# A change to a kernel

A Trainium2 kernel in raw Bass. Each change is traced through the code before it is run; then its result is given, and at the end why.

## The inputs

From the reference program:

~~~python
kernel_name = 'mk_conv_preact_d2_conv_nhwc64_r2_83c83b'
~~~

The reference program's inputs, by name, type and shape:

~~~text
x: float32 [32, 64, 32, 32]
L0_conv_qkv_w: float32 [64, 192]
L0_conv_qkv_b: float32 [192]
L0_conv_proj_w: float32 [64, 64]
L0_conv_proj_b: float32 [64]
L0_conv_meta_w1: float32 [2, 128]
L0_conv_meta_b1: float32 [128]
L0_conv_meta_w2: float32 [128, 4]
L0_conv_meta_b2: float32 [4]
L0_conv_tau: float32 [4]
L0_conv_ln1_g: float32 [64]
L0_conv_ln1_b: float32 [64]
L0_conv_ln2_g: float32 [64]
L0_conv_ln2_b: float32 [64]
L0_conv_ffn_w1: float32 [64, 256]
L0_conv_ffn_b1: float32 [256]
L0_conv_ffn_w2: float32 [256, 64]
L0_conv_ffn_b2: float32 [64]
L1_conv_conv_w: float32 [16, 64]
L1_conv_W1: float32 [448, 448]
L1_conv_b1: float32 [448]
L1_conv_W2: float32 [448, 448]
L1_conv_b2: float32 [448]
L1_conv_out_w: float32 [64, 7]
~~~

## The kernel

This version passes the check below. Parts that the changes do not touch are left out, as marked.

~~~python
from contextlib import ExitStack
import numpy as np
import concourse.bass as bass
from concourse import mybir
F32 = mybir.dt.float32
U32 = mybir.dt.uint32
ALU = mybir.AluOpType
ACT = mybir.ActivationFunctionType
X = mybir.AxisListType.X
B, C, H, W = 32, 64, 32, 32
PAIRS = B // 2
PIX = H * W
WS, SHIFT, HEADS = 8, 4, 4
DH = C // HEADS
TOK = WS * WS
UNITS = 2 * PAIRS
COLS = 512
# ... lines 18 to 20 left out
META = 128
NORM_FLOOR = 1e-18
HALVES = ((0, 64), (64, 128))
# ... lines 24 to 26 left out
TOP = 6
OC = C // 10 + 1
INDIM = TOP * C + TOK
MT = INDIM // 4
OUTDIM = TOK * OC
def after(eng, sem, count, limit=None):
    if isinstance(count, int):
        if limit is not None:
            count = min(count, limit)
        if count <= 0:
            return
    eng.wait_ge(sem, count)
def there(index, limit):
    return not isinstance(index, int) or 0 <= index < limit
def build(nc, x, qkv_w, proj_w, meta_w1, meta_b1, meta_w2, meta_b2, tau, ffn_w1, ffn_b1, ffn_w2,
          conv_w, mlp_w1, mlp_b1, mlp_w2, mlp_b2, out_w, c_vecs, c_consts, c_rel, c_mask, c_iota,
          rec_dram, bias_dram, out):
    with ExitStack() as whole:
        def sb(stack, name, shape, dt=F32):
            return stack.enter_context(nc.sbuf_tensor(name, shape, dt))
        def ps(stack, name, shape):
            return stack.enter_context(nc.psum_tensor(name, shape, F32))
        def sem(stack, name):
            return stack.enter_context(nc.semaphore(name))
        xs = sb(whole, "xs", [128, PAIRS, PIX])
        consts = sb(whole, "consts", [128, 3 * 128 + HEADS])
        ident, sum_head, sum_image = (consts[:, 128 * n:128 * (n + 1)] for n in range(3))
# ... lines 54 to 58 left out
        def group_norm(stage, tag, src, dst, arrive, copy_out=None):
            n = {k: sem(stage, f"{tag}_{k}") for k in
# ... lines 61 to 99 left out
            def scalar(eng, p, k):
                if there(p, PAIRS):
                    after(eng, n["centred"], p + 1)
                    after(eng, n["sqsum"], p - 1)
                    eng.activation(square[:, k], dst[:, p], ACT.Square).then_inc(n["square"], 1)
# ... lines 105 to 136 left out
        forward_in = sem(whole, "forward_in")
# ... lines 138 to 145 left out
        with ExitStack() as stage:
            consts_in = sem(stage, "consts_in")
            w_in = sem(stage, "w_in")
            zeroed = sem(stage, "zeroed")
            chain = sem(stage, "chain")
            hid_ps_ready = sem(stage, "hid_ps_ready")
            hid_ready = sem(stage, "hid_ready")
            bias_ps_ready = sem(stage, "bias_ps_ready")
            bias_rows_ready = sem(stage, "bias_rows_ready")
            bias_out = sem(stage, "bias_out")
            bias_in = sem(stage, "bias_in")
            bp_mean = sem(stage, "bp_mean")
            x_in = [sem(stage, f"x_in{k}") for k in range(2)]
# ... lines 159 to 167 left out
            hid = sb(stage, "hid", [META, COLS])
            bias_rows = sb(stage, "bias_rows", [HEADS, TOK * TOK // COLS, COLS])
            bias_q = sb(stage, "bias_q", [128, HEADS, TOK])
            hid_ps = ps(stage, "hid_ps", [128, COLS])
# ... lines 172 to 177 left out
            loads = [(vecs[:, :], c_vecs), (rel[:, :, :], c_rel), (mw1[:, :], meta_w1), (mb1[:, :], column(meta_b1)),
# ... lines 179 to 186 left out
            n1, gn_run, gn_v, gn_t, gn_a, gn_p, _ = group_norm(stage, "gn1", xs, xs, x_arrives)
            def bias_tensor(pe, i, k):
                if k == 0:
                    after(pe, hid_ready, i)
                    if isinstance(i, int):
                        pe.wait_ge(w_in, 16 * len(loads))
# ... lines 193 to 199 left out
            def bias_scalar(act, i, k):
                if k == 0:
                    if isinstance(i, int):
                        act.wait_ge(w_in, 16 * len(loads))
                    after(act, hid_ps_ready, i + 1)
                    after(act, bias_ps_ready, i)
                    act.activation(hid[:, :], hid_ps[:, :], ACT.Relu, bias=mb1[:, 0:1]).then_inc(hid_ready, 1)
                else:
                    after(act, bias_ps_ready, i + 1)
                    act.activation(bias_rows[:, i], bias_ps[0:HEADS, :], ACT.Identity,
                                   bias=mb2[:, 0:1]).then_inc(bias_rows_ready, 1)
            with nc.Block() as block:
                @block.sync
                def _(sp):
                    def load_pair(i, k):
                        after(sp, x_in[k], 32 * i)
                        for a, (lo, hi) in enumerate(HALVES):
                            sp.dma_start(xs[lo:hi, 2 * i + k], x_pairs[a, :, 2 * i + k]).then_inc(x_in[k], 16)
                    sp.dma_start(consts[:, :], c_consts).then_inc(consts_in, 16)
                    load_pair(0, 0)
                    load_pair(0, 1)
                    with sp.Fori(1, PAIRS // 2) as i:
                        load_pair(i, 0)
                        load_pair(i, 1)
                    sp.wait_ge(bias_rows_ready, CHUNKS)
                    sp.dma_start(bias_dram, bias_rows[:, :, :].rearrange("h n m -> h (n m)")).then_inc(bias_out, 16)
                    sp.wait_ge(bias_out, 16)
                    for lo, hi in HALVES:
                        sp.dma_start(bias_q[lo:hi], bias_dram.rearrange("h (q k) -> q h k", k=TOK)).then_inc(bias_in, 16)
                @block.scalar
                def _(act):
                    act.preload_act_table_set(EXP_LN)
                    act.wait_ge(zeroed, 1)
                    for dst, src in loads:
                        act.dma_start(dst, src).then_inc(w_in, 16)
                    act.wait_ge(chain, 4)
                    gn_run(act, gn_a, beside=bias_scalar)
                @block.gpsimd
                def _(pool):
                    pool.memset(wqkv[:, :, :], 0.0)
                    pool.memset(wp[:, :], 0.0).then_inc(zeroed, 1)
                    gn_run(pool, gn_p)
                @block.vector
                def _(dve):
                    links = [0]
                    def link(ins):
                        links[0] += 1
                        ins.then_inc(chain, 1)
                        dve.wait_ge(chain, links[0])
                    link(dve.memset(eps[:, 0:1], 1e-5))
                    link(dve.memset(eps[:, 1:2], NORM_FLOOR))
                    dve.wait_ge(consts_in, 16)
                    link(dve.tensor_scalar(mean_image, sum_image, 1.0 / C, None, ALU.mult))
                    link(dve.tensor_scalar(mean_group[:, :], sum_image, 1.0 / (C * H), None, ALU.mult))
                    gn_run(dve, gn_v)
                    dve.wait_ge(w_in, 16 * len(loads))
                    link(dve.tensor_scalar(tau_sb[:, :], tau_sb[:, :], 0.01, None, ALU.max))
                    link(dve.reciprocal(tau_sb[:, :], tau_sb[:, :]))
                    link(dve.tensor_tensor(head_scale[:, :], tau_sb[:, :], delta, ALU.mult))
                    link(dve.tensor_reduce(small[:, 0:1], pw[:, :], X, ALU.add))
                    link(dve.tensor_scalar(small[:, 1:2], small[:, 0:1], -1.0 / C, None, ALU.mult))
                    for lo, hi in HALVES:
                        link(dve.tensor_scalar(wp[lo:hi, lo:hi], pw[lo:hi, :], small[lo:hi, 1:2], None, ALU.add))
                    dve.wait_ge(bp_mean, 1)
                    link(dve.tensor_tensor(bp[:, :], proj_bias, bp_ps[:, 0:1], ALU.subtract))
                    dve.wait_ge(bias_in, 32)
                    for kind in range(4):
                        for w in range(2):
                            last = dve.tensor_tensor(
                                bias_tab[:, kind, w], bias_q[:, :, :],
                                mask[:, kind, w].unsqueeze(1).broadcast_to([128, HEADS, TOK]), ALU.add)
                    link(last)
                @block.tensor
                def _(pe):
                    pe.wait_ge(chain, 4)
                    gn_run(pe, gn_t, beside=bias_tensor)
                    pe.matmul(bp_ps[:, 0:1], mean_image, proj_bias, start=True, stop=True).then_inc(bp_mean, 1)
        xu = xs[:, :, :].rearrange("c p (j n) -> c (p j) n", j=2)
        def gather_pieces(j):
            for wi in range(2):
                r = 16 * j + WS * wi + SHIFT
                rows = [(r, 0, WS)] if r + WS <= H else [(r, 0, H - r), (0, H - r, WS)]
# ... lines 282 to 291 left out
        with ExitStack() as stage:
            s = {k: sem(stage, k) for k in (
# ... lines 294 to 318 left out
            zero = sem(stage, "zero")
            forward_zero = sem(stage, "forward_zero")
# ... lines 321 to 331 left out
            def tensor_slot(pe, u, j, q, g):
# ... lines 333 to 341 left out
                if there(n, DUOS):
# ... lines 343 to 357 left out
                    last.then_inc(s["mixed"], 1)
# ... lines 359 to 410 left out
            def scalar_slot(act, u, j, q, g):
# ... lines 412 to 418 left out
                if there(n, DUOS):
                    after(act, s["shifted"], n + 1)
                    t = sc[:, (4 * j + q - 1) % 8]
                    act.activation(t, t, ACT.Exp).then_inc(s["exped"], 1)
                if q == 0 and there(u - 2, UNITS):
                    after(act, s["mixed"], 4 * u - 4)
                    after(act, s["proj_ps"], u - 2)
                    act.activation(ob[:, :], o_ps[:, :], ACT.Identity, bias=bv).then_inc(s["heads_copied"], 1)
                if q == 0 and there(u + 1, UNITS):
                    after(act, s["q_norm_ps"], u + 2)
                    after(act, s["q_spread"], u + 1)
                    act.activation(rq[:, :], qn_ps[:, :], ACT.Ln, bias=eps[:, 1:2]).then_inc(s["q_ln"], 1)
                    after(act, s["k_norm_ps"], u + 2)
                    after(act, s["k_scaled"], u + 1)
                    act.activation(rk[:, :], kn_ps[:, :], ACT.Ln, bias=eps[:, 1:2]).then_inc(s["k_ln"], 1)
# ... lines 434 to 437 left out
                if q == 1 and there(u + 2, UNITS):
                    after(act, s["q_ps_ready"], u + 3)
                    after(act, s["q_spread"], u + 1)
                    act.activation(q_sb[j][:, :], qn_ps[:, :], ACT.Identity, bias=bq).then_inc(s["q_ready"], 1)
                    after(act, s["q_norm_ps"], u + 2)
                    act.activation(q_sq[:, :], qn_ps[:, :], ACT.Square, bias=bq).then_inc(s["q_sq_ready"], 1)
# ... lines 444 to 446 left out
                    act.activation(k_sb[j][:, :], kn_ps[:, :], ACT.Identity, bias=bk).then_inc(s["k_ready"], 1)
                if q == 2 and there(u - 2, UNITS):
# ... lines 449 to 452 left out
                    act.activation(cc[j][:, :], qn_ps[:, :], ACT.Identity, bias=bp[:, 0:1]).then_inc(s["centred"], 1)
# ... lines 454 to 456 left out
                if q == 3 and there(u - 2, UNITS):
                    after(act, s["var_ps_ready"], u - 1)
                    after(act, s["scaled"], u - 2)
                    act.activation(rs[:, :], vv_ps[:, :], ACT.Ln, bias=eps[:, 0:1]).then_inc(s["var_ln"], 1)
                    act.wait_ge(s["var_ln"], u - 1)
                    act.activation(rs[:, :], rs[:, :], ACT.Exp, scale=-0.5).then_inc(s["rstd_ready"], 1)
                if q == 3 and there(u + 1, UNITS):
                    after(act, s["xw_ready"], u + 3 if j == 1 else u + 2, UNITS)
                    act.activation(xu[:, u + 1], xw[1 - j][:, :], ACT.Identity, bias=b1).then_inc(s["xw_saved"], 1)
            def vector_slot(dve, u, j, q, g):
# ... lines 467 to 486 left out
                if there(n, DUOS):
                    after(dve, s["exped"], n + 1)
                    after(dve, s["row_recip"], n - 1)
                    dve.tensor_reduce(sm[:, (q - 1) % 2], sc[:, (4 * j + q - 1) % 8].rearrange("c w h k -> c (w h) k"),
                                      X, ALU.add).then_inc(s["row_sum"], 1)
# ... lines 492 to 547 left out
            with nc.Block() as block:
                @block.tensor
                def _(pe):
                    pe.wait_ge(zero, 2)
                    units(pe, tensor_slot)
                @block.scalar
                def _(act):
                    act.preload_act_table_set(EXP_LN)
                    act.wait_ge(zero, 2)
                    units(act, scalar_slot)
                @block.vector
                def _(dve):
                    dve.memset(qd[0][:, :, :, :], 0.0)
                    dve.memset(qd[1][:, :, :, :], 0.0).then_inc(zero, 1)
                    dve.wait_ge(zero, 2)
                    units(dve, vector_slot)
                @block.sync
                def _(sp):
                    sp.wait_ge(forward_zero, 1)
                    for dst, src in forward_loads:
                        sp.dma_start(dst, src).then_inc(forward_in, 16)
                @block.gpsimd
                def _(pool):
                    pool.memset(fw1[:, :, :, :], 0.0).then_inc(forward_zero, 1)
                    pool.memset(vd[0][:, :, :, :], 0.0)
                    pool.memset(vd[1][:, :, :, :], 0.0).then_inc(zero, 1)
                    units(pool, pool_slot)
        attention.close()
        x1 = sb(whole, "x1", [128, PAIRS, PIX])
        with ExitStack() as stage:
            s = {k: sem(stage, "f_" + k) for k in (
                "chain", "hid_ps", "gelu", "out_ps", "centred", "var_ps", "ln", "rstd", "normed",
                "update", "skipped", "b2_mean", "x_biased", "done")}
            FORWARD_LINKS = 4
            x_back = [sem(stage, f"x_back{k}") for k in range(2)]
# ... lines 583 to 593 left out
            def steps(eng, step):
# ... lines 595 to 599 left out
                with eng.Fori(2, UNITS // 4 - 1) as i:
# ... lines 601 to 603 left out
            def tensor_step(pe, u, k):
                if there(u, UNITS):
                    for m in range(4):
                        after(pe, s["gelu"], 4 * u - 3 + m)
                        pe.matmul(h_ps[m][:, :], fw1[:, m % 2, m // 2], xu[:, u], start=True, stop=True).then_inc(s["hid_ps"], 1)
                if there(u - 1, UNITS):
# ... lines 610 to 612 left out
                    for m in range(4):
                        after(pe, s["gelu"], 4 * u - 3 + m)
                        lo, hi = HALVES[m % 2]
# ... lines 616 to 623 left out
            def scalar_step(act, u, k):
                if there(u, UNITS):
                    for m in range(4):
                        after(act, s["hid_ps"], 4 * u + m + 1)
                        after(act, s["out_ps"], u - 1)
                        act.activation(hs[:, k % 2, m], h_ps[m][:, :], ACT.Gelu, bias=fb1[:, m // 2:m // 2 + 1])\
                           .then_inc(s["gelu"], 1)
                if there(u - 1, UNITS):
                    after(act, s["out_ps"], u)
                    after(act, s["update"], u - 4)
                    act.activation(cc[:, (k - 1) % 4], c_ps[(k - 1) % 2][:, :], ACT.Identity, bias=fb2[:, 0:1])
                    after(act, s["var_ps"], u - 2)
                    act.activation(csq[:, (k - 1) % 2], c_ps[(k - 1) % 2][:, :], ACT.Square, bias=fb2[:, 0:1])\
                       .then_inc(s["centred"], 1)
                if k % 2 == 1 and there(u - 3, UNITS):
                    act.preload_act_table_set(EXP_LN)
                    for d in (3, 2):
                        after(act, s["var_ps"], u - d + 1)
                        after(act, s["normed"], u - d - 1)
                        act.activation(rs[:, (k - d) % 2], v_ps[(k - d) % 2][:, :], ACT.Ln, bias=eps[:, 0:1])\
# ... lines 644 to 648 left out
            def vector_step(dve, u, k):
                if k % 2 == 1 and there(u - 3, UNITS):
# ... lines 651 to 654 left out
                    for d in (3, 2):
                        dve.wait_ge(s["normed"], u - d + 1)
                        after(dve, s["skipped"], u - d - 1)
                        dve.scalar_tensor_tensor(upd[:, (k - d) % 2], cc[:, (k - d) % 4], g2, xu[:, u - d],
                                                 ALU.mult, ALU.add).then_inc(s["update"], 1)
                    pair = (u - 3) // 2 if isinstance(u, int) else (u - k) // 2 + (k - 3) // 2
                    kp = ((k - 3) // 2) % 2
                    for d in (3, 2):
# ... lines 663 to 666 left out
                        for pc in gather_pieces(j):
                            img, win = piece(xr[:, kp], upd[:, (k - d) % 2], *pc)
                            dst, _ = piece(x1[:, pair], upd[:, (k - d) % 2], *pc)
                            last = dve.tensor_tensor(dst, img, win, ALU.add)
                        last.then_inc(s["skipped"], 1)
            def sync_pair(sp, p, k):
                after(sp, s["skipped"], 2 * p - 2)
                for a, (lo, hi) in enumerate(HALVES):
                    sp.dma_start(xr[lo:hi, k], x_pairs[a, :, p]).then_inc(x_back[k], 16)
            def pool_pair(pool, i, k):
                after(pool, x_back[k], 32 * (i + 1))
                pool.tensor_tensor(xr[:, k], xr[:, k], b2.broadcast_to([128, PIX]), ALU.add).then_inc(s["x_biased"], 1)
            def in_pairs(eng, step, n=PAIRS // 2):
                step(0)
                with eng.Fori(1, n) as i:
                    step(i)
            with nc.Block() as block:
                @block.sync
                def _(sp):
                    in_pairs(sp, lambda i: (sync_pair(sp, 2 * i, 0), sync_pair(sp, 2 * i + 1, 1)))
                @block.gpsimd
                def _(pool):
                    in_pairs(pool, lambda i: (pool_pair(pool, i, 0), pool_pair(pool, i, 1)))
                @block.vector
                def _(dve):
                    links = [0]
                    def link(ins):
                        links[0] += 1
                        ins.then_inc(s["chain"], 1)
                        dve.wait_ge(s["chain"], links[0])
                    dve.wait_ge(forward_in, 16 * len(forward_loads))
                    link(dve.tensor_reduce(fsum[:, :, 0], fw2_in[:, :, :], X, ALU.add))
                    link(dve.tensor_scalar(fsum[:, :, 1], fsum[:, :, 0], -1.0 / C, None, ALU.mult))
                    link(dve.tensor_tensor(fw2[:, :, :], fw2_in[:, :, :],
                                           fsum[:, :, 1].unsqueeze(2).broadcast_to([128, 2, C]), ALU.add))
                    dve.wait_ge(s["b2_mean"], 1)
                    link(dve.tensor_tensor(fb2[:, :], ffn_bias, c_ps[0][:, 0:1], ALU.subtract))
                    steps(dve, vector_step)
                @block.tensor
                def _(pe):
                    pe.wait_ge(forward_in, 16 * len(forward_loads))
                    pe.matmul(c_ps[0][:, 0:1], mean_image, ffn_bias, start=True, stop=True)\
                      .then_inc(s["b2_mean"], 1)
                    steps(pe, tensor_step)
                @block.scalar
                def _(act):
                    act.wait_ge(forward_in, 16 * len(forward_loads))
                    act.wait_ge(s["chain"], FORWARD_LINKS)
                    steps(act, scalar_step)
        ys = xs
# ... lines 717 to 722 stand in the diff
            turn = sb(stage, "turn", [128, 8, TURN])
            cw_in = sb(stage, "cw_in", [128, BLOCKS])
            ynow = sb(stage, "ynow", [128, 2, PIX])
            turn_ps = [ps(stage, f"turn_ps{k}", [128, 2, TURN]) for k in range(4)]
            n2, gn_run, gn_v, gn_t, gn_a, gn_p, rstd2 = group_norm(stage, "gn2", x1, ys, lambda eng, p, k: None)
            def blocks(k, gp):
                return ynow[:, k, 128 * gp:128 * (gp + 1)]
            def pool_scale(pool, p, k):
                if not there(p, PAIRS):
                    return
                after(pool, n2["rstd"], p + 1)
                after(pool, n2["square"], p + 1)
                after(pool, s["turned"], 4 * (p - 1))
                shape = [128, 4, WS, WS]
                for gy in range(4):
                    last = pool.tensor_tensor(
                        ynow[:, k].rearrange("c (y x h w) -> c y x h w", y=4, x=4, h=WS)[:, gy],
                        ys[:, p].rearrange("c (y h x w) -> c y x h w", y=4, x=4, h=WS)[:, gy],
                        rstd2[:, k].rearrange("c (x w) -> c x w", x=4).unsqueeze(2).broadcast_to(shape), ALU.mult)
                last.then_inc(n2["normed"], 1)
            def tensor_turn(pe, p, k):
                gn_t(pe, p, k)
                m = p - 2
                if not there(m, PAIRS):
# ... lines 747 to 752 left out
                                         start=True, stop=True)
                    last.then_inc(s["turned"], 1)
            def scalar_turn(act, p, k):
                gn_a(act, p, k)
                m = p - 2
                if not there(m, PAIRS):
                    return
                for b in range(4):
                    after(act, s["turned"], 4 * m + 1 + b)
                    act.activation(yt[:, m, 2 * b:2 * b + 2], turn_ps[b][:, :, 0:128], ACT.Copy)
                    act.activation(raw_scores[:, m, 2 * b:2 * b + 2], turn_ps[b][:, :, 128:TURN], ACT.Copy)\
                       .then_inc(s["turn_copied"], 1)
            with nc.Block() as block:
                @block.sync
# ... lines 767 to 774 stand in the diff
                    pool.tensor_copy(turn[:, :, 0:128], ident.unsqueeze(1).broadcast_to([128, 8, 128]))\
                        .then_inc(s["zero"], 1)
                    for a, (lo, hi) in enumerate(HALVES):
                        pool.wait_ge(s["zero"], 2 + a)
                        pool.tensor_copy(
# ... lines 780 to 785 stand in the diff
                @block.scalar
                def _(act):
                    act.preload_act_table_set(EXP_LN)
                    gn_run(act, scalar_turn)
                @block.tensor
                def _(pe):
                    pe.wait_ge(s["zero"], 4)
# ... lines 793 to 848 stand in the diff
                        for a, (lo, hi) in enumerate(HALVES):
                            sp.dma_start(out_pairs[a, :, p], x1[lo:hi, p]).then_inc(s["stored"], 16)
                    store(0)
# ... lines 852 to 863 stand in the diff
                    def link(ins):
                        links[0] += 1
                        ins.then_inc(s["pick"], 1)
                        dve.wait_ge(s["pick"], links[0])
                    for b, (lo, hi) in enumerate(HALVES):
# ... lines 869 to 877 stand in the diff
                    link(dve.tensor_tensor(pr[:, :, :], e[:, :, :], esum[:, :].unsqueeze(2).broadcast_to(full), ALU.mult))
                    for t in range(4):
                        last = dve.max(top[:, t], pr[:, t])
                    link(last)
                    for t in range(4):
# ... lines 883 to 896 stand in the diff
                    link(dve.tensor_tensor(cm[:, :, :], cm[:, :, :], st[:, :, :], ALU.mult))
                    link(dve.tensor_tensor(st[:, :, :], st[:, :, :], pr[:, :, :], ALU.subtract))
                    link(dve.tensor_tensor(st[:, :, :], st[:, :, :], pr[:, :, :], ALU.add))
                    for k in range(TOP):
                        last = dve.scalar_tensor_tensor(sel[:, k].rearrange("c t l -> c (t l)"),
                                                        cm[:, :, :].rearrange("c t l -> c (t l)"), float(k + 1),
                                                        st[:, :, :].rearrange("c t l -> c (t l)"),
# ... lines 904 to 954 stand in the diff
                    for t in range(2):
                        pe.transpose(psb[t][:, 0:128], scores[:, 8 * t:8 * t + 8].rearrange("c p g a -> c (p g a)"),
# ... lines 957 to 1021 stand in the diff
    head = (rows[:, None] // DH == rows[None, :] // DH).astype(np.float32)
    image = (rows[:, None] // C == rows[None, :] // C).astype(np.float32)
    delta = ((rows[:, None] % C) // DH == np.arange(HEADS)[None, :]).astype(np.float32)
    at = np.arange(WS)
    coords = np.stack(np.meshgrid(at, at, indexing="ij"), 0).reshape(2, -1)
    rel = (coords[:, :, None] - coords[:, None, :]).reshape(2, -1).astype(np.float32)
    rel = (np.sign(rel) * np.log1p(np.abs(rel))).astype(np.float32).reshape(2, -1, COLS)
    mask = np.zeros((128, 4, 2, TOK), np.float32)
    for kind in range(4):
        for w in range(2):
            low = kind // 2 == 1
            right = kind % 2 == 1 and w == 1
            ty, tx = np.arange(TOK) // WS, np.arange(TOK) % WS
# ... lines 1035 to 1037 left out
    iota = np.tile(np.arange(TOK, dtype=np.float32), (128, 1))
    return {"c_consts": np.concatenate([ident, head, image, delta], axis=1), "c_rel": rel, "c_mask": mask,
            "c_iota": iota}
_L0 = ["qkv_w", "proj_w", "meta_w1", "meta_b1", "meta_w2", "meta_b2", "tau", "ffn_w1", "ffn_b1", "ffn_w2"]
_VECTORS = ["qkv_b", "proj_b", "ln1_g", "ln1_b", "ln2_g", "ln2_b", "ffn_b2"]
_L1 = ["conv_w", "W1", "b1", "W2", "b2", "out_w"]
_INS = ["x"] + [f"L0_conv_{n}" for n in _L0] + [f"L1_conv_{n}" for n in _L1]
def kernel(**inputs):
# ... lines 1046 to 1052 left out
    vectors = np.concatenate([vectors[name].reshape(-1, C) for name in _VECTORS]).T
    vectors = np.ascontiguousarray(np.tile(vectors, (2, 1)))
    given["L1_conv_b1"] = given["L1_conv_b1"].reshape(4, MT).T
# ... lines 1056 to 1061 left out
    args.append(nc.dram_tensor("rec_scratch", (512, OUTDIM), F32, kind="Internal").ap())
    args.append(nc.dram_tensor("bias_scratch", (HEADS, TOK * TOK), F32, kind="Internal").ap())
    args.append(nc.dram_tensor("out_0_dram", (B, C, H, W), F32, kind="ExternalOutput").ap())
# ... lines 1065 to 1067 left out
~~~

## The check

Each version is built for the chip and then run in the instruction-level simulator with its race detector on. The run must end, and the outputs must be finite and agree with the reference within bounds. A version can fail by a data race, a semaphore race, a deadlock, NaN or inf, wrong values, a read of memory that it has not written, or a refusal by the build. The simulator fills memory that was never written with NaN and refuses most reads of bytes that still belong to an earlier tile.

## Change 1, to the kernel above

~~~diff
--- before.py
+++ after.py
@@ -717,6 +717,25 @@
         yt = xs[:, :, :].rearrange("c p (g n) -> c p g n", g=8)
         scores = sb(whole, "scores_sb", [128, PAIRS, 8, 2])
         raw_scores = sb(whole, "raw_scores", [128, PAIRS, 8, 2 * 2])
+        tail_in = sem(whole, "tail_in")
+        tail_zero = sem(whole, "tail_zero")
+        w1 = sb(whole, "w1", [128, TOP // 2, INDIM])
+        w1s = sb(whole, "w1s", [128, INDIM])
+        w2 = sb(whole, "w2", [MT, 4, OUTDIM])
+        mb = sb(whole, "mb", [MT, 4])
+        mb2r = sb(whole, "mb2r", [1, OUTDIM])
+        one = sb(whole, "one", [1, 128])
+        ow = sb(whole, "ow", [128, 128])
+        iota = sb(whole, "iota", [128, TOK])
+        PICKS = 32
+        r = sb(whole, "r", [128, 2, 64, PICKS])
+        st_t = sb(whole, "st_t", [128, 2, 256])
+        tail_loads = [(iota[:, :], c_iota),
+                      (w1[:, :, :], mlp_w1[0:TOP * C].rearrange("(s k) n -> k s n", k=2 * C)),
+                      (w2[:, :, :], mlp_w2.rearrange("(m k) n -> k m n", k=MT)), (mb[:, :], mlp_b1),
+                      (mb2r[:, :], mlp_b2.rearrange("(a n) -> a n", a=1))]
+        for a, (lo, hi) in enumerate(HALVES):
+            tail_loads += [(w1s[lo:hi, :], mlp_w1[TOP * C:INDIM]), (ow[OC * a:OC * (a + 1), lo:hi], out_w)]
         with ExitStack() as stage:
             s = {k: sem(stage, "y_" + k) for k in ("w_in", "zero", "turned", "turn_copied")}
             TURN = 128 + 4
@@ -767,8 +786,12 @@
                 def _(sp):
                     for lo, hi in HALVES:
                         sp.dma_start(cw_in[lo:hi, :], conv_w).then_inc(s["w_in"], 16)
+                    sp.wait_ge(tail_zero, 1)
+                    for dst, src in tail_loads:
+                        sp.dma_start(dst, src).then_inc(tail_in, 16)
                 @block.gpsimd
                 def _(pool):
+                    pool.memset(ow[:, :], 0.0).then_inc(tail_zero, 1)
                     pool.memset(turn[:, :, :], 0.0).then_inc(s["zero"], 1)
                     pool.wait_ge(s["zero"], 1)
                     pool.wait_ge(s["w_in"], 32)
@@ -780,6 +803,9 @@
                             turn[lo:hi, :, 128:TURN].rearrange("c g (b a) -> c g b a", a=2)[:, :, :, a],
                             cw_in[lo:hi, :].rearrange("c (g b) -> c g b", b=2)).then_inc(s["zero"], 1)
                     gn_run(pool, pool_scale)
+                    pool.memset(one[:, :], 1.0)
+                    pool.memset(st_t[:, :, :], 0.0)
+                    pool.memset(r[:, :, :, :], 0.0).then_inc(tail_zero, 1)
                 @block.vector
                 def _(dve):
                     gn_run(dve, gn_v)
@@ -793,56 +819,55 @@
                     gn_run(pe, tensor_turn)
         with ExitStack() as stage:
             s = {k: sem(stage, "t_" + k) for k in (
-                "w_in", "own", "rows", "exped", "pick", "zero", "picked_t", "picked_copied", "st_t", "st_copied", "gathered",
-                "feat", "hid_ps", "hid", "rec_ps", "rec", "rec_out", "mixed", "added", "stored")}
-            rec_in = sem(stage, "rec_in")
-            w1 = sb(stage, "w1", [128, TOP, INDIM])
-            w1s = sb(stage, "w1s", [128, INDIM])
-            w2 = sb(stage, "w2", [MT, 4, OUTDIM])
-            mb = sb(stage, "mb", [MT, 4])
-            mb2r = sb(stage, "mb2r", [1, OUTDIM])
-            one = sb(stage, "one", [1, 128])
-            ow = sb(stage, "ow", [2 * OC, 128])
-            iota = sb(stage, "iota", [128, TOK])
+                "own", "rows", "exped", "pick", "picked_t", "picked_copied", "st_t", "st_copied", "gathered",
+                "gathered_copied", "feat_ps", "feat_a", "feat_b", "hid_ps", "hid", "rec_ps", "rec", "mixed",
+                "added", "stored")}
+            rec_out = [sem(stage, f"rec_out{h}") for h in range(2)]
+            rec_in = [sem(stage, f"rec_in{h}") for h in range(2)]
             e = sb(stage, "e", [128, 4, TOK])
-            pr, st, cm, oh = (sb(stage, n, [128, 4, TOK]) for n in ("pr", "st", "cm", "oh"))
+            pr, st, cm = (sb(stage, n, [128, 4, TOK]) for n in ("pr", "st", "cm"))
             esum = sb(stage, "esum", [128, 4])
             top = sb(stage, "top", [128, 4, 8])
             tidx = sb(stage, "tidx", [128, 4, 8], U32)
             tidf = sb(stage, "tidf", [128, 4, 8])
             zeros = sb(stage, "zeros", [128, TOK])
             sel = sb(stage, "sel", [128, TOP, 4, TOK])
-            r = sb(stage, "r", [128, 2, 2, TOP, 128])
-            st_t = sb(stage, "st_t", [128, 2, 256])
-            feat = sb(stage, "feat", [128, TOP, 256])
+            picked = [sb(stage, f"picked{k}", [128, 4, 128]) for k in range(2)]
+            feat = sb(stage, "feat", [128, TOP // 2, 2, 256])
             hid = sb(stage, "mlp_hid", [MT, 4, COLS])
             rec = sb(stage, "rec_sb", [128, 4, OUTDIM])
-            grid = yt[0:2 * OC, :, :, :].rearrange("o p g n -> o p (g n)")
+            grid = yt.rearrange("o p g n -> o p (g n)")
             psb = [ps(stage, f"bank{k}", [128, COLS]) for k in range(8)]
-            loads = [(w2[:, :, :], mlp_w2.rearrange("(m k) n -> k m n", k=MT)),
-                     (mb[:, :], mlp_b1),
-                     (mb2r[:, :], mlp_b2.rearrange("(a n) -> a n", a=1)),
-                     (iota[:, :], c_iota)]
-            for a, (lo, hi) in enumerate(HALVES):
-                loads += [(w1[lo:hi, :, :], mlp_w1[0:TOP * C].rearrange("(s c) n -> c s n", c=C)),
-                          (w1s[lo:hi, :], mlp_w1[TOP * C:INDIM]),
-                          (ow[OC * a:OC * (a + 1), lo:hi], out_w)]
-            PROJ = 3
+            ROW_TILES = (0, 2, 1, 3)
+            def spread_picks(copy, n, t, half, b):
+                lo, hi = HALVES[b]
+                return copy(
+                    r[lo:hi, t, :, 2 * (TOP * b + 3 * half):2 * (TOP * b + 3 * half + 3)]
+                    .rearrange("c p (s a) -> c s p a", a=2),
+                    psb[n % 2][lo:hi, 0:384].rearrange("c (s p a) -> c s p a", s=3, a=2))
+            def spread_feat(copy, n, a):
+                lo, hi = HALVES[a]
+                src = psb[6 + n % 2][lo:hi, :].rearrange("c (m x) -> c m x", x=PICKS)[:, :, 0:4 * TOP]
+                src = src.rearrange("c m (b s q a) -> c m b s q a", b=2, q=2, a=2)
+                for q, (q_lo, q_hi) in enumerate(HALVES):
+                    last = copy(feat[q_lo:q_hi, :, a, 32 * n:32 * (n + 1)].rearrange("c s (m b) -> c m b s", b=2),
+                                src[:, :, :, :, q, a])
+                return last
             with nc.Block() as block:
                 @block.sync
                 def _(sp):
-                    sp.wait_ge(s["zero"], 3)
-                    for dst, src in loads:
-                        sp.dma_start(dst, src).then_inc(s["w_in"], 16)
-                    for t in range(4):
-                        sp.wait_ge(s["rec"], t + 1)
-                        sp.dma_start(rec_dram[128 * t:128 * (t + 1), :], rec[:, t]).then_inc(s["rec_out"], 16)
-                    sp.wait_ge(s["rec_out"], 64)
-                    sp.wait_ge(s["gathered"], 8)
-                    for a in range(2):
-                        sp.dma_start(grid[OC * a:OC * (a + 1)].rearrange("o p (g l) -> o (p g) l", l=TOK),
-                                     rec_dram[256 * a:256 * (a + 1)].rearrange("r (o l) -> o r l", l=TOK))\
-                          .then_inc(rec_in, 16)
+                    for i, t in enumerate(ROW_TILES):
+                        sp.wait_ge(s["rec"], i + 1)
+                        sp.dma_start(rec_dram[128 * t:128 * (t + 1), :], rec[:, t]).then_inc(rec_out[i // 2], 16)
+                        if i % 2 == 0:
+                            continue
+                        h = i // 2
+                        sp.wait_ge(rec_out[h], 32)
+                        for a in range(2):
+                            rows = slice(256 * a + 128 * h, 256 * a + 128 * (h + 1))
+                            sp.dma_start(grid[OC * a:OC * (a + 1), 8 * h:8 * (h + 1)]
+                                         .rearrange("o p (g l) -> o (p g) l", l=TOK),
+                                         rec_dram[rows].rearrange("r (o l) -> o r l", l=TOK)).then_inc(rec_in[h], 16)
                     out_pairs = out.rearrange("(a p) c h w -> a c p (h w)", a=2)
                     def store(p):
                         sp.wait_ge(s["added"], 2 * p + 2)
@@ -852,12 +877,6 @@
                     with sp.Fori(1, PAIRS) as p:
                         store(p)
                     sp.wait_ge(s["stored"], 32 * PAIRS)
-                @block.gpsimd
-                def _(pool):
-                    pool.memset(ow[:, :], 0.0).then_inc(s["zero"], 1)
-                    pool.memset(one[:, :], 1.0).then_inc(s["zero"], 1)
-                    pool.memset(st_t[:, :, :], 0.0)
-                    pool.memset(r[:, :, :, :, :], 0.0).then_inc(s["zero"], 1)
                 @block.vector
                 def _(dve):
                     links = [0]
@@ -869,9 +888,8 @@
                         last = dve.tensor_copy(scores[lo:hi], raw_scores[lo:hi, :, :, 2 * b:2 * b + 2])
                     last.then_inc(s["own"], 1)
                     dve.memset(zeros[:, :], 0.0)
-                    dve.wait_ge(s["zero"], 3)
+                    dve.wait_ge(tail_in, 16 * len(tail_loads))
                     dve.wait_ge(s["exped"], 2)
-                    dve.wait_ge(s["w_in"], 16 * len(loads))
                     full = [128, 4, TOK]
                     link(dve.tensor_reduce(esum[:, :], e[:, :, :], X, ALU.add))
                     link(dve.reciprocal(esum[:, :], esum[:, :]))
@@ -883,14 +901,12 @@
                         last = dve.max_index(tidx[:, t], top[:, t], pr[:, t])
                     link(last)
                     link(dve.tensor_copy(tidf[:, :, :], tidx[:, :, :]))
-                    positions = iota[:, :].unsqueeze(1).broadcast_to(full)
                     for k in range(TOP):
-                        one_hot = tidf[:, :, k:k + 1].broadcast_to(full)
-                        if k == 0:
-                            link(dve.tensor_tensor(st[:, :, :], positions, one_hot, ALU.is_equal))
-                        else:
-                            link(dve.tensor_tensor(oh[:, :, :], positions, one_hot, ALU.is_equal))
-                            link(dve.tensor_tensor(st[:, :, :], st[:, :, :], oh[:, :, :], ALU.add))
+                        last = dve.tensor_tensor(sel[:, k], iota[:, :].unsqueeze(1).broadcast_to(full),
+                                                 tidf[:, :, k:k + 1].broadcast_to(full), ALU.is_equal)
+                    link(last)
+                    link(dve.tensor_reduce(st[:, :, :].rearrange("c t l -> c (t l)"),
+                                           sel[:, :, :, :].rearrange("c k t l -> c (t l) k"), X, ALU.add))
                     for t in range(4):
                         last = dve.tensor_tensor_scan(cm[:, t], st[:, t], zeros[:, :], 0.0, ALU.add, ALU.add)
                     link(last)
@@ -904,51 +920,56 @@
                                                         ALU.is_equal, ALU.mult)
                     link(last)
                     assert links[0] == N_PICK
-                    for t in range(2):
-                        for half in range(2):
-                            n = 2 * t + half
-                            dve.wait_ge(s["picked_t"], n + 1)
-                            for b, (lo, hi) in enumerate(HALVES):
-                                last = dve.tensor_copy(
-                                    r[lo:hi, t, b, 3 * half:3 * half + 3],
-                                    psb[n % 2][lo:hi, 0:384].rearrange("c (s n) -> c s n", s=3))
-                            last.then_inc(s["picked_copied"], 1)
+                    dve.wait_ge(tail_zero, 2)
+                    for n in range(4):
+                        dve.wait_ge(s["picked_t"], n + 1)
+                        spread_picks(dve.tensor_copy, n, n // 2, n % 2, 0).then_inc(s["picked_copied"], 1)
                     dve.wait_ge(s["st_t"], 1)
                     for b, (lo, hi) in enumerate(HALVES):
                         last = dve.tensor_copy(st_t[lo:hi].rearrange("c a (n b) -> c a n b", b=2)[:, :, :, b],
                                                psb[2][lo:hi, 0:256].rearrange("c (n a) -> c a n", a=2))
                     last.then_inc(s["st_copied"], 1)
                     for n in range(8):
-                        dve.wait_ge(s["gathered"], n + 1)
-                        for a, (lo, hi) in enumerate(HALVES):
-                            last = dve.tensor_copy(
-                                feat[lo:hi, :, 32 * n:32 * (n + 1)].rearrange("c s (m b) -> c m b s", b=2),
-                                psb[PROJ + n % 4][lo:hi, 0:384].rearrange("c (m b s a) -> c a m b s", b=2, s=TOP, a=2)[:, a])
-                        last.then_inc(s["feat"], 1)
-                    for t in range(4):
-                        dve.wait_ge(s["rec_ps"], t + 1)
-                        dve.tensor_copy(rec[:, t], psb[t % 2][:, 0:OUTDIM]).then_inc(s["rec"], 1)
+                        dve.wait_ge(s["feat_ps"], n + 1)
+                        spread_feat(dve.tensor_copy, n, 0).then_inc(s["feat_a"], 1)
+                    for i, t in enumerate(ROW_TILES):
+                        dve.wait_ge(s["rec_ps"], i + 1)
+                        dve.tensor_copy(rec[:, t], psb[4 + i][:, 0:OUTDIM]).then_inc(s["rec"], 1)
                     def add(p):
                         for half in range(2):
                             dve.wait_ge(s["mixed"], 2 * p + half + 1)
                             v = x1[:, p, COLS * half:COLS * (half + 1)]
-                            dve.tensor_tensor(v, v, psb[4 + half][:, :], ALU.add).then_inc(s["added"], 1)
+                            dve.tensor_tensor(v, v, psb[half][:, :], ALU.add).then_inc(s["added"], 1)
                     add(0)
                     with dve.Fori(1, PAIRS) as p:
                         add(p)
                 @block.scalar
                 def _(act):
+                    def copy(dst, src):
+                        return act.activation(dst, src, ACT.Copy)
                     act.preload_act_table_set(EXP_LN)
                     for t in range(2):
                         act.wait_ge(s["rows"], t + 1)
                         act.activation(e[:, 2 * t:2 * t + 2], psb[t][:, 0:128].rearrange("c (b l) -> c b l", b=2),
                                        ACT.Exp).then_inc(s["exped"], 1)
-                    act.wait_ge(s["w_in"], 16 * len(loads))
+                    act.wait_ge(tail_zero, 2)
+                    for n in range(4):
+                        act.wait_ge(s["picked_t"], n + 1)
+                        spread_picks(copy, n, n // 2, n % 2, 1).then_inc(s["picked_copied"], 1)
+                    def spread(n):
+                        act.wait_ge(s["feat_ps"], n + 1)
+                        spread_feat(copy, n, 1).then_inc(s["feat_b"], 1)
+                    for n in range(8):
+                        act.wait_ge(s["gathered"], n + 1)
+                        after(act, s["feat_ps"], n - 1)
+                        copy(picked[n % 2][:, :, :], psb[4 + n % 2][:, :].rearrange("c (m k) -> c m k", m=4))\
+                            .then_inc(s["gathered_copied"], 1)
+                        if n >= 1:
+                            spread(n - 1)
+                    spread(7)
                     for m in range(4):
-                        for a in range(2):
-                            act.wait_ge(s["hid_ps"], 2 * m + a + 1)
-                            act.activation(hid[:, m, 256 * a:256 * (a + 1)], psb[4 * a + m][0:MT, 0:256], ACT.Relu,
-                                           bias=mb[:, m:m + 1]).then_inc(s["hid"], 1)
+                        act.wait_ge(s["hid_ps"], m + 1)
+                        act.activation(hid[:, m], psb[m][0:MT, :], ACT.Relu, bias=mb[:, m:m + 1]).then_inc(s["hid"], 1)
                 @block.tensor
                 def _(pe):
                     pe.wait_ge(s["own"], 1)
@@ -957,65 +978,70 @@
                                      ident).then_inc(s["rows"], 1)
                     pe.wait_ge(s["pick"], N_PICK)
                     pe.wait_ge(s["exped"], 2)
-                    for t in range(2):
-                        for half in range(2):
-                            n = 2 * t + half
-                            if n >= 2:
-                                pe.wait_ge(s["picked_copied"], n - 1)
-                            for k in range(3):
-                                last = pe.transpose(psb[n % 2][:, 128 * k:128 * (k + 1)],
-                                                    sel[:, 3 * half + k, 2 * t:2 * t + 2].rearrange("c b l -> c (b l)"),
-                                                    ident)
-                            last.then_inc(s["picked_t"], 1)
+                    for n in range(4):
+                        t, half = n // 2, n % 2
+                        after(pe, s["picked_copied"], 2 * (n - 1))
+                        for k in range(3):
+                            last = pe.transpose(psb[n % 2][:, 128 * k:128 * (k + 1)],
+                                                sel[:, 3 * half + k, 2 * t:2 * t + 2].rearrange("c b l -> c (b l)"),
+                                                ident)
+                        last.then_inc(s["picked_t"], 1)
                     for t in range(2):
                         last = pe.transpose(psb[2][:, 128 * t:128 * (t + 1)],
                                             st[:, 2 * t:2 * t + 2].rearrange("c b l -> c (b l)"), ident)
                     last.then_inc(s["st_t"], 1)
-                    pe.wait_ge(s["picked_copied"], 4)
-                    pe.wait_ge(s["zero"], 3)
-                    for n in range(8):
-                        if n >= 4:
-                            pe.wait_ge(s["feat"], n - 3)
+                    pe.wait_ge(s["picked_copied"], 8)
+                    def gather(n):
+                        after(pe, s["gathered_copied"], n - 1)
                         for m in range(16):
-                            p, gp = 2 * n + m // 8, m % 8
-                            row = 16 * (p % 8) + 2 * gp
-                            last = pe.matmul(psb[PROJ + n % 4][:, 24 * m:24 * (m + 1)], yt[:, p, gp],
-                                             r[:, p // 8, :, :, row:row + 2], start=True, stop=True)
+                            p, gp, j = 2 * n + m // 8, m % 8, m % 4
+                            last = pe.matmul(psb[4 + n % 2][PICKS * j:PICKS * (j + 1), 128 * (m // 4):128 * (m // 4 + 1)],
+                                             r[:, p // 8, 8 * (p % 8) + gp], yt[:, p, gp], start=True, stop=True)
                         last.then_inc(s["gathered"], 1)
-                    pe.wait_ge(s["feat"], 8)
+                    def turn_back(n):
+                        pe.wait_ge(s["gathered_copied"], n + 1)
+                        after(pe, s["feat_a"], n - 1)
+                        after(pe, s["feat_b"], n - 1)
+                        for m in range(4):
+                            last = pe.transpose(psb[6 + n % 2][:, 128 * m:128 * (m + 1)], picked[n % 2][:, m], ident)
+                        last.then_inc(s["feat_ps"], 1)
+                    gather(0)
+                    for n in range(1, 8):
+                        gather(n)
+                        turn_back(n - 1)
+                    turn_back(7)
+                    pe.wait_ge(s["feat_a"], 8)
+                    pe.wait_ge(s["feat_b"], 8)
                     pe.wait_ge(s["st_copied"], 1)
-                    pe.wait_ge(s["w_in"], 16 * len(loads))
+                    pe.wait_ge(tail_in, 16 * len(tail_loads))
                     for m in range(4):
                         cols = slice(MT * m, MT * (m + 1))
-                        for k in range(TOP):
-                            for a, (lo, hi) in enumerate(HALVES):
-                                pe.matmul(psb[4 * a + m][0:MT, 0:256], w1[lo:hi, k, cols], feat[lo:hi, k],
-                                          start=(k == 0), stop=False)
-                        for a in range(2):
-                            pe.matmul(psb[4 * a + m][0:MT, 0:256], w1s[:, cols], st_t[:, a],
-                                      start=False, stop=True).then_inc(s["hid_ps"], 1)
-                    pe.wait_ge(s["hid"], 8)
-                    for t in range(4):
-                        if t >= 2:
-                            pe.wait_ge(s["rec"], t - 1)
+                        for k in range(TOP // 2):
+                            pe.matmul(psb[m][0:MT, :], w1[:, k, cols], feat[:, k].rearrange("c a n -> c (a n)"),
+                                      start=(k == 0), stop=False)
+                        pe.matmul(psb[m][0:MT, :], w1s[:, cols], st_t[:, :, :].rearrange("c a n -> c (a n)"),
+                                  start=False, stop=True).then_inc(s["hid_ps"], 1)
+                    pe.wait_ge(s["hid"], 4)
+                    for i, t in enumerate(ROW_TILES):
                         for m in range(4):
-                            pe.matmul(psb[t % 2][:, 0:OUTDIM], hid[:, m, 128 * t:128 * (t + 1)], w2[:, m],
+                            pe.matmul(psb[4 + i][:, 0:OUTDIM], hid[:, m, 128 * t:128 * (t + 1)], w2[:, m],
                                       start=(m == 0), stop=False)
-                        pe.matmul(psb[t % 2][:, 0:OUTDIM], one[:, :], mb2r[:, :], start=False, stop=True)\
+                        pe.matmul(psb[4 + i][:, 0:OUTDIM], one[:, :], mb2r[:, :], start=False, stop=True)\
                           .then_inc(s["rec_ps"], 1)
-                    pe.wait_ge(rec_in, 32)
                     def mix(p):
                         for half in range(2):
                             after(pe, s["added"], 2 * p - 1 + half)
                             for y in range(2):
                                 blk = grid[:, p].rearrange("o (y x h w) -> o y h x w", y=4, x=4, h=8)[:, 2 * half + y]
-                                last = pe.matmul(psb[4 + half][:, 256 * y:256 * (y + 1)], ow[:, :], blk,
+                                last = pe.matmul(psb[half][:, 256 * y:256 * (y + 1)], ow[:, :], blk,
                                                  start=True, stop=True)
                             last.then_inc(s["mixed"], 1)
-                    mix(0)
-                    with pe.Fori(1, PAIRS) as p:
-                        mix(p)
-N_PICK = 3 + 1 + 1 + 1 + (1 + 2 * (TOP - 1)) + 1 + 3 + 1
+                    for h in range(2):
+                        pe.wait_ge(rec_in[h], 32)
+                        mix(8 * h)
+                        with pe.Fori(8 * h + 1, 8 * (h + 1)) as p:
+                            mix(p)
+N_PICK = 13
 def shape_constants():
     rows = np.arange(128)
     ident = np.eye(128, dtype=np.float32)
~~~

### Trace

1. Hunks in order.
- Hunk 1 moves the tail weights, `r` and `st_t` to `whole`, and adds `tail_in`, `tail_zero` and `PICKS = 32`. `w1` becomes `[128, 3, 448]` and `ow` `[128, 128]`.
- Hunks 2 and 3 put the tail loads on sync and the memsets on pool in the turn stage.
- Hunk 4 has new semaphores (`gathered_copied`, `feat_ps`, `feat_a`, `feat_b`, two `rec_out`, two `rec_in`), `picked`, a new `feat`, `spread_picks`, `spread_feat` and a store in two halves.
- Hunk 5 drops the pool block.
- Hunk 7 builds the one-hots in `sel` and reduces them to `st`.
- Hunk 8 splits the PSUM copies between vector and scalar.
- Hunk 9 has gather into banks 4/5, transpose back into 6/7, hid in 0-3, rec in 4-7 and mix in 0/1, with `N_PICK = 13`.

2. Space, last stage.
- Printed `whole` buffers: xs and x1 131072, consts 1552, scores 1024, raw 2048, w1 5376, w1s 1792, w2 7168, mb 16, mb2r 1792, one 512, ow 512, iota 256, r 16384, st_t 2048. Sum 171552.
- Stage buffers: e 1024, pr/st/cm 3072, esum 16, top/tidx/tidf 384, zeros 256, sel 6144, picked 4096, feat 6144, hid 8192, rec 7168. Sum 36496.
- Total 208048, against about 212992 usable. The old layout is 1792 less.
- The remaining `whole` buffers are in left-out lines. `fw1` (2048), `fw2_in` (512) and the two mean matrices (1024) still fit, so this is tight but not shown to overflow.

3. Are the moved loads initialised and ordered? Sync does `sp.wait_ge(tail_zero, 1)` after pool's `memset(ow...)`, then sends seven DMAs on `tail_in`. Vector and tensor wait for `16 * len(tail_loads)`, the full count. `one` is set to 1.0 and `st_t` and `r` are zeroed before `tail_zero` reaches 2, and both `dve.wait_ge(tail_zero, 2)` and `act.wait_ge(tail_zero, 2)` stand before the `r` writes. `mb` is read after `hid_ps`, which follows tensor's wait on `tail_in`. These close.

4. Count of `link` calls: esum, reciprocal, pr = 3; max 4; max_index 5; tidf 6; one-hots 7; reduce 8; scan 9; three tensor_tensor 12; sel 13. `N_PICK = 13` agrees. The rewrite of `sel` follows the reduce's own link.

5. Picks, banks 0 and 1. Tensor, for n = 0..3: `after(pe, s["picked_copied"], 2 * (n - 1))`, three transposes into `psb[n % 2]`, then `picked_t` + 1.
- n = 0: count -2, no wait. n = 1: count 0, no wait. n = 2: wait ≥ 2. n = 3: wait ≥ 4.
- Vector: `dve.wait_ge(s["picked_t"], n + 1)`, copies partitions 0-63, `.then_inc(s["picked_copied"], 1)`.
- Scalar: the same wait, copies partitions 64-127, also `.then_inc(s["picked_copied"], 1)`.
- The halves lie in different quadrants, so the two readers do not collide with each other.

6. Does the wait at n = 2 prove that both readers of bank 0 are done? The value 2 is meant to be vector n=0 plus scalar n=0. Tensor issues n=0 and n=1 with no wait between, so `picked_t` reaches 2 on its own. Vector may then run n=0 and n=1 and bring `picked_copied` to 2 while scalar has not finished n=0. Nothing holds vector's n=1 behind scalar's n=0: its only wait is `picked_t` ≥ 2. Different increments can therefore meet this wait, and the transposes of n=2 may overwrite bank 0 at partitions 64-127 while scalar reads it.

7. The wait of 4 at n = 3 has a like question. Vector n=0..2 and scalar n=0 also make 4, with scalar n=1 unfinished on bank 1. So two waits are ambiguous. The wait of 8 is the total of all increments and is sound. In the same change the later copies use one semaphore per engine, `feat_a` and `feat_b`, which do not have this fault.

8. Gather. `psb[4 + n % 2][32j:32j+32, ...]` takes `r[..., 32]` as lhsT and `yt[:, p, gp]` as rhs: K=128, M=32, N=128, output starting at 0/32/64/96. The Trainium skill's tensor engine page allows those column positions. Each product is a single start/stop group, so clearing bits in its bank and quadrant harms nothing. Picks 24-31 are zeros from the memset.

9. Gather order. gather(2) needs `gathered_copied` ≥ 1; scalar copy 2 needs `feat_ps` ≥ 1, given by turn_back(0), which stands before gather(2). turn_back(2) needs `feat_a` and `feat_b` ≥ 1; scalar does spread(0) after copy 1. Last trip: turn_back(7) waits 8, copy 7 waits `feat_ps` ≥ 6. No cycle.

10. Indices. Column `32*m + x` of bank 6/7 holds pick x, split as (b s q a), with slot 2s+q. `feat` row 64q+c at s meets `w1` row 128s+64q+c from `"(s k) n -> k s n"`. The row index 32n+2m+b matches 16p+2gp+b. Consistent.

11. Rec and mix. hid uses banks 0-3 after `picked_copied` 8 and `st_copied`; rec uses 4-7 after `feat_a` and `feat_b` 8; mix uses 0/1 after `hid` 4. `ROW_TILES` 0, 2 give rows 0-127 and 256-383, which are `rows` for h=0. `rec_out[h]` waits for its full 32 and `rec_in[h]` likewise. mix(0..7) reads grid pairs 0-7 while the second half writes 8-15, so they are disjoint. Partitions 14-127 of `grid` hold finite old values against zero rows of `ow`.

12. Weighing. The one fault found is the shared `picked_copied`: its waits for 2 and 4 can be met by different sets of vector and scalar increments. The bank overwrite is only a possible consequence that depends on timing, whereas the ambiguous wait stands in the program's structure. A data race report on bank 0 is the second candidate, and the tight space sum a weaker third. The forecast is a semaphore race at `picked_copied`.

Verdict before the run: it fails with a semaphore race (chance of passing: 10 in 100).

### Result

The version failed with a semaphore race.

~~~text
SemaphoreRace: DVE (I-5154) increments semaphore 201:t_picked_copied from 2 to 3 and is not ordered after PE (I-5311)'s wait for it >= 2, which can be met by Activation (I-5236) (incremented it to 2) and also by this update: on hardware the wait may pass after either.
~~~

## Trying a fix

Step 6 found this: PE (I-5311)'s wait for `picked_copied` >= 2 is n = 2. Activation (I-5236) or DVE (I-5154, here 2 to 3) may meet it. Step 7's wait for 4 has the same slip. Each copying engine needs its own count, as `feat_a` and `feat_b` have.

~~~diff
--- before.py
+++ after.py
@@ -820,5 +820,5 @@
         with ExitStack() as stage:
             s = {k: sem(stage, "t_" + k) for k in (
-                "own", "rows", "exped", "pick", "picked_t", "picked_copied", "st_t", "st_copied", "gathered",
+                "own", "rows", "exped", "pick", "picked_t", "picked_a", "picked_b", "st_t", "st_copied", "gathered",
                 "gathered_copied", "feat_ps", "feat_a", "feat_b", "hid_ps", "hid", "rec_ps", "rec", "mixed",
                 "added", "stored")}
@@ -924,5 +924,5 @@
                     for n in range(4):
                         dve.wait_ge(s["picked_t"], n + 1)
-                        spread_picks(dve.tensor_copy, n, n // 2, n % 2, 0).then_inc(s["picked_copied"], 1)
+                        spread_picks(dve.tensor_copy, n, n // 2, n % 2, 0).then_inc(s["picked_a"], 1)
                     dve.wait_ge(s["st_t"], 1)
                     for b, (lo, hi) in enumerate(HALVES):
@@ -956,5 +956,5 @@
                     for n in range(4):
                         act.wait_ge(s["picked_t"], n + 1)
-                        spread_picks(copy, n, n // 2, n % 2, 1).then_inc(s["picked_copied"], 1)
+                        spread_picks(copy, n, n // 2, n % 2, 1).then_inc(s["picked_b"], 1)
                     def spread(n):
                         act.wait_ge(s["feat_ps"], n + 1)
@@ -981,5 +981,6 @@
                     for n in range(4):
                         t, half = n // 2, n % 2
-                        after(pe, s["picked_copied"], 2 * (n - 1))
+                        after(pe, s["picked_a"], n - 1)
+                        after(pe, s["picked_b"], n - 1)
                         for k in range(3):
                             last = pe.transpose(psb[n % 2][:, 128 * k:128 * (k + 1)],
@@ -991,5 +992,6 @@
                                             st[:, 2 * t:2 * t + 2].rearrange("c b l -> c (b l)"), ident)
                     last.then_inc(s["st_t"], 1)
-                    pe.wait_ge(s["picked_copied"], 8)
+                    pe.wait_ge(s["picked_a"], 4)
+                    pe.wait_ge(s["picked_b"], 4)
                     def gather(n):
                         after(pe, s["gathered_copied"], n - 1)
~~~

Each new semaphore has one incrementing engine. The waits for 1 at n = 2 and 2 at n = 3 therefore name the copies of n - 2 on both engines, and the two waits for 4 cover all eight copies. One more semaphore beside index 201 should fit within 256, and no buffer grows. The remaining risk is a fault that the race hid, in the column-tiled gather, the spread patterns or the split store; the trace finds those consistent. Chance of passing: 85 in 100.

The patched version passed the check.

The pass bears out the cause: with `picked_a` and `picked_b` the race is gone and no second fault shows; the patched version was not run on a chip. The patch cures the fault. Each wait names the n - 2 copy of both engines, so the order is only what reusing banks 0 and 1 needs. The split of the copies stays, and no other printed place needs mending.

## Why change 1 failed

The rule, which the message applies, where every increment is by 1 as here: an increment that a wait does not count must be ordered after the wait, or after the increments that the wait did count. Such an increment that is ordered after neither can stand in for a counted one.

Before the change, vector alone raised `picked_copied`. Its increments followed one another, so each value named one copy.

A chip could be harmed (not run): by the code, transposes for n=2 may overwrite bank 0 under an unfinished reader, and the PSUM page of the Trainium skill says that a TensorE write colliding with such a read raises an error and that the colliding read returns wrong data.

The trace in hindsight. Steps 6 and 7 decided it and hold, and the final 8 is indeed the total of two engines times four copies. One count in the trace is false: step 3 says that sync sends seven DMAs on `tail_in`, but `tail_loads` has five entries and two more for each half, so nine. The waits use `16 * len(tail_loads)`, so that step's conclusion stands. The space sum in step 2 left open the buffers in left-out lines; the repair leaves all sizes alone and the patched version passes, so that doubt is settled for the build. The step 12 candidate of a data race on bank 0 was not reported separately, and the patched version removes the ordering gap behind it.

To carry over. When a copy that guards a buffer's reuse is split over two engines, check that each wait below the final total cannot be met by one engine running ahead; a summed count below that total does not by itself show that both have finished the copies that the wait is meant to cover.
